# A change to a kernel

A Trainium2 kernel in raw Bass. Each change is traced through the code before it is run; then its result is given, and at the end why.

## The inputs

From the reference program:

~~~python
kernel_name = 'mk_conv_attn_hybrid_d2_conv_nhwc512_r4_d98976'
~~~

The reference program's inputs, by name, type and shape:

~~~text
x: float32 [16, 32, 32, 128]
L0_conv_qkv_w: float32 [384, 128]
L0_conv_q_bias: float32 [128]
L0_conv_v_bias: float32 [128]
L0_conv_logit_scale: float32 [16, 1, 1]
L0_conv_cpb_w1: float32 [128, 2]
L0_conv_cpb_b1: float32 [128]
L0_conv_cpb_w2: float32 [16, 128]
L0_conv_proj_w: float32 [128, 128]
L0_conv_proj_b: float32 [128]
L0_conv_norm1_g: float32 [128]
L0_conv_norm1_b: float32 [128]
L0_conv_fc1_w: float32 [512, 128]
L0_conv_fc1_b: float32 [512]
L0_conv_fc2_w: float32 [128, 512]
L0_conv_fc2_b: float32 [128]
L0_conv_norm2_g: float32 [128]
L0_conv_norm2_b: float32 [128]
L1_attn_Wqkv: float32 [128, 384]
L1_attn_Wout: float32 [128, 128]
L1_attn_bout: float32 [128]
L1_attn_conv_w: float32 [33, 1, 2, 16]
L1_ffn_gate_w: float32 [8, 128]
L1_ffn_gate_b: float32 [8]
L1_ffn_sw1: float32 [2, 512, 128]
L1_ffn_sb1: float32 [2, 512]
L1_ffn_sw2: float32 [2, 128, 512]
L1_ffn_sb2: float32 [2, 128]
L1_ffn_rw1: float32 [8, 512, 128]
L1_ffn_rb1: float32 [8, 512]
L1_ffn_rw2: float32 [8, 128, 512]
L1_ffn_rb2: float32 [8, 128]
~~~

## The kernel

This version passes the check below. Parts that the changes do not touch are left out, as marked.

~~~python
from contextlib import ExitStack
import math
import numpy as np
import concourse.bass as bass
from concourse import mybir
F32 = mybir.dt.float32
F16 = mybir.dt.float16
ALU = mybir.AluOpType
ACT = mybir.ActivationFunctionType
X = mybir.AxisListType.X
C = 128
P = 128
HW = 32
WS, SS = 8, 4
N = WS * WS
T = HW * HW
NP = T // P
NH, HD = 16, 8
# ... lines 19 to 32 left out
    def __init__(self, sem, per, by=1):
        self.sem, self.per, self.by = sem, per, by
    def at(self, turn, n):
        return turn * (self.per * self.by) + n * self.by
def window_constants():
# ... lines 38 to 51 left out
    keys = np.zeros((4, 32, 4, 4, N), np.float16)
# ... lines 53 to 65 left out
    return rel, queries.reshape(P, 4, P), keys.reshape(P, 4, 4, N), y, x
def build(nc, NB, A, out):
    _, _, _, KY, KX = window_constants()
    with ExitStack() as ctx:
# ... lines 70 to 81 left out
        x1d = nc.dram_tensor("x1_dram", [NB, T, C], F32).ap()
        mid = nc.dram_tensor("mid_dram", [NB, T, C], F32).ap()
        res = nc.dram_tensor("res_dram", [NB, T, C], F32).ap()
        psum = ctx.enter_context(nc.psum_tensor("psum", [P, 8 * 512], F32))
        def apart(eng):
            eng.sem_inc(s_apart, 1)
# ... lines 88 to 117 left out
        def phase_setup(c1, W):
            with ExitStack() as c2:
# ... lines 120 to 137 left out
                selk = keep("selk", [P, 4, 4, N], F16)
                rpbx = keep("rpbx", [P, NH // 2, N])
# ... lines 140 to 153 left out
                sig = sb("sig", [P, N, NH])
# ... lines 155 to 170 left out
                with nc.Block() as block:
# ... lines 172 to 198 left out
                    def _(ac):
                        ac.wait_ge(s_ve, 1)
                        ac.activation(ls[:], ls[:], ACT.Exp).then_inc(s_ac, 1)
# ... lines 202 to 211 left out
                        for k in range(2):
                            half = slice(64 * k, 64 * k + 64)
                            ac.activation(rpbx[half].rearrange("q h n -> q n h"),
                                          sig[half].rearrange("q n (h k) -> q n h k", k=2)[:, :, :, k], ACT.Exp, scale=16.0)\
# ... lines 216 to 255 left out
                    def _(pe):
# ... lines 257 to 259 left out
                        for m in range(N):
# ... lines 261 to 273 left out
        def phase_attention(c1, W):
# ... lines 275 to 278 left out
            wqkT, projT, g1, be1, qb2, pb2, msk, eps, mx2, selk, rpbx, vd = (
                W[k] for k in "wqkT projT g1 be1 qb2 pb2 msk eps mx2 selk rpbx vd".split())
            xw = sb("xw", [P, NP, C])
            xT = sb("xT", [P, 2, 4, 2, N])
# ... lines 283 to 287 left out
            qm = sb("qm", [P, 2, 2, 2, 2, 2, N])
            mT = sb("mT", [P, 2, P], F16)
            pT = sb("pT", [P, 2, 4, 2, 2 * N])
# ... lines 291 to 299 left out
            heads, turned = beside[:, :, 0:256], beside[:, :, 256:512]
# ... lines 301 to 305 left out
            (s_ps, mx_ok, mT_ps, mT_ok, t_ps, pr_ok, pe_ok, o_ps, rs_ok, on_ok, onT_ps, onT_ok, v_ps, v_ok, pj_ps, st_ok, mv_ok, h_ok, ve_ok, rstd_ok,
             xb_ok, x1_ok) = (psig(k) for k in (
                 "s_ps mx_ok mT_ps mT_ok t_ps pr_ok pe_ok o_ps rs_ok on_ok onT_ps onT_ok v_ps v_ok pj_ps st_ok mv_ok h_ok ve_ok rstd_ok "
# ... lines 309 to 312 left out
            class Pair:
# ... lines 314 to 320 left out
                def real(self):
                    return not isinstance(self.b, int) or 0 <= self.b < NB
# ... lines 323 to 328 left out
            def met(eng, s, q, n=1):
                if q.real():
                    eng.wait_ge(s.sem, (s.per * s.by) * NP * q.b + s.by * (s.per * q.p + n))
            def unit(eng, s, q, n=1):
                if q.real():
                    eng.wait_ge(s.sem, (s.per * s.by) * (NP // 2) * q.b + s.by * (s.per * q.u + n))
            PIECES = [1, 2] * 3 + [2, 4]
            def landed(eng, q):
                if q.real():
                    eng.wait_ge(x_in[q.p].sem, 16 * PIECES[q.p] * (q.b + 1))
            def written(eng, q):
                if q.real():
                    eng.wait_ge(stored[q.p].sem, 16 * PIECES[q.p] * (q.b + 1))
# ... lines 342 to 357 left out
                    yield slice(0, 96), cols[:, 0:96].rearrange("p (y k x) -> p k y x", k=3, x=4)
                    yield slice(96, P), cols[:, 96:P]
            def beats(eng, body):
                for s in range(-7, NP * NB + 4):
                    body(Pair(0, s))
            with nc.Block() as block:
                @block.sync
                def _(sp):
                    def load(q):
                        if q.real():
                            met(sp, xb_ok, q - 8)
                            apart(sp)
                            unit(sp, xT_ps, q - 8)
                            apart(sp)
                            for q0, n, src in pieces(q, A["x"]):
                                sp.dma_start(xw[q0:q0 + n, q.p, :], src).then_inc(x_in[q.p].sem, 16)
                    for p in range(3):
                        load(Pair(0, p))
                    def beat(s):
                        load(s + 10)
                        q = s - 3
                        if q.real():
                            met(sp, x1_ok, q)
                            apart(sp)
                            for q0, n, dst in pieces(q, x1d):
                                sp.dma_start(dst, x1[q0:q0 + n, q.p, :]).then_inc(stored[q.p].sem, 16)
                    beats(sp, beat)
                    for p in range(NP):
                        written(sp, Pair(NB - 1, p))
# ... lines 387 to 392 stand in the diff
                            met(gp, mv_ok, q)
                            apart(gp)
                            gp.tensor_tensor(rstd[:, k:k + 1], mv[:, k, 1:2], eps[:, 0:1], ALU.add).then_inc(ve_ok.sem, 1)
                            met(gp, ve_ok, q)
                            gp.tensor_tensor(rstd[:, k:k + 1], rstd[:, k:k + 1], nhalf[:, 0:1], ALU.pow)\
                                .then_inc(rstd_ok.sem, 1)
                        q = s + 3
                        if q.real():
# ... lines 401 to 411 stand in the diff
                    def value_rows(q):
                        if q.real():
                            met(ac, v_ps, q)
                            met(ac, o_ps, q - 8)
                            for k in range(2):
                                half = slice(64 * k, 64 * k + 64)
                                src = bank(5)[half, 256:512].rearrange("p (w h k d) -> p w h k d", w=2, k=2, d=HD)
                                i = ac.activation(vd[half, q.u, 2 * q.odd:2 * q.odd + 2, :, k, 0:HD], src[:, :, :, k, :], ACT.Copy)
                            i.then_inc(v_ok.sem, 1)
                    def masked(q, g):
                        if q.real():
                            ac.activation(qm[:, q.u % 2, :, g % 2, :, g // 2, :],
                                          bank(4)[:, 0:2 * P].rearrange("p (a w t) -> p a w t", a=2, w=2), ACT.Copy, scale=msk[:, g:g + 1]).then_inc(qm_ok.sem, 1)
                    def beat(s):
                        if not s.odd:
                            q = s + 6
                            if q.real():
                                unit(ac, xT_ps, q)
                                met(ac, v_ps, q - 3)
                                ac.activation(xT[:, q.u % 2], bank(5)[:, 0:2 * P].rearrange("p (a t) -> p a t", t=N).unsqueeze(2)
                                              .to_broadcast([P, 4, 2, N]), ACT.Copy).then_inc(xT_ok.sem, 1)
                            q = s + 2
                            if q.real():
                                unit(ac, tr_ps, q)
                                met(ac, t_ps, q - 3)
                                ac.activation(kT[:, q.u % 2].rearrange("p a t -> p (a t)"), bank(4)[:, 2 * P:4 * P], ACT.Copy)\
                                    .then_inc(kT_ok.sem, 1)
                            masked(q, 0)
                            masked(q, 1)
                        else:
                            q = s + 5
                            if q.real():
                                unit(ac, qk_ps, q)
                                unit(ac, tr_ps, q - 4)
                                ac.activation(qk[:, q.u % 2].rearrange("p a k c -> p (a k c)"), bank(4), ACT.Copy)\
                                    .then_inc(qk_ok.sem, 1)
                        q = s - 2
                        if q.real():
                            met(ac, onT_ps, q)
                            met(ac, pj_ps, q - 2)
                            ac.activation(onT[:, q.odd, :], bank(6)[:, 0:P], ACT.Copy).then_inc(onT_ok.sem, 1)
# ... lines 453 to 467 stand in the diff
                            unit(ac, qk_ok, q)
                            unit(ac, ss_ok, q - 2)
                            ac.activation(sq[:], qk[:, q.u % 2].rearrange("p a k c -> p (a k c)"), ACT.Square)\
                                .then_inc(sq_ok.sem, 1)
                    beats(ac, beat)
                @block.vector
                def _(ve):
                    C1, C2, ONE = 0.703952253, 2.38924456, 1.0 + 3.2e-7
                    def beat(s):
                        q = s - 2
                        if q.real():
                            met(ve, o_ps, q)
                            ve.reciprocal(rs[:], heads_out[:, :, HD]).then_inc(rs_ok.sem, 1)
                            met(ve, rs_ok, q)
                            met(ve, onT_ps, q - 2)
                            ve.tensor_tensor(on[:, q.odd, :].rearrange("p (h d) -> p h d", d=HD), heads_out[:, :, 0:HD],
                                             rs[:].unsqueeze(2).to_broadcast([P, NH, HD]), ALU.mult).then_inc(on_ok.sem, 1)
                        q = s + 1
                        if q.real():
                            met(ve, s_ps, q)
                            met(ve, mT_ps, q - 2)
                            ve.tensor_reduce(mx2[:, q.kind(), :].rearrange("p (j r) -> p j r", j=4)[:, :, 0:4],
                                             heads.rearrange("q j (g m) -> q j g m", g=4), X, ALU.max).then_inc(mx_ok.sem, 1)
                        q = s - 3
                        if q.real():
                            k = q.p % 4
                            met(ve, rstd_ok, q)
                            met(ve, xb_ok, q)
                            met(ve, h_ok, q)
# ... lines 497 to 514 left out
                        if s.odd and q.real():
# ... lines 516 to 522 left out
                            ve.tensor_tensor(q3, q3, y0.unsqueeze(2).to_broadcast([P, 4 * NH, HD]), ALU.mult)\
                                .then_inc(qn_ok.sem, 1)
                        q = s - 2
                        if q.real():
                            k = q.p % 4
                            y = bank(6)[:, P:2 * P]
                            met(ve, pj_ps, q)
                            ve.bn_stats(st[:, k, :], y).then_inc(st_ok.sem, 1)
                            met(ve, st_ok, q)
                            apart(ve)
                            ve.bn_aggr(mv[:, k, :], st[:, k, :]).then_inc(mv_ok.sem, 1)
                            met(ve, mv_ok, q)
                            ve.scalar_tensor_tensor(out=h1[:, q.odd, :], in0=y, scalar=mv[:, k, 0:1], in1=g1[:],
                                                    op0=ALU.subtract, op1=ALU.mult).then_inc(h_ok.sem, 1)
                    beats(ve, beat)
                @block.tensor
                def _(pe):
                    high = lambda a: a.bitcast(BF16).rearrange("p (n two) -> p n two", two=2)[:, :, 1]
                    def rows(j):
                        return slice(32 * j, 32 * j + 32)
                    def half(w):
                        return slice(64 * w, 64 * w + 64)
                    def scores(q):
                        unit(pe, kT_ok, q)
                        unit(pe, qm_ok, q, 4)
                        met(pe, pr_ok, q - 2)
                        met(pe, mx_ok, q - 1)
                        for w in range(2):
                            for k in range(2):
                                for j in range(4):
                                    i = pe.matmul(bank(j)[:, 64 * (2 * w + k):64 * (2 * w + k) + 64],
                                                  high(qm[rows(j), q.u % 2, q.odd, k, w].rearrange("p g t -> p (g t)")),
                                                  high(kT[rows(j), q.u % 2, q.odd, half(w)]), start=True, stop=True)
                        i.then_inc(s_ps.sem, 1)
                    def turned_scores(q):
                        met(pe, mx_ok, q + 1)
                        met(pe, mT_ok, q)
                        for w in range(2):
                            for k in range(2):
                                for j in range(4):
                                    pe.matmul(bank(j)[half(k), 256 + P * w:256 + P * w + P], selk[rows(j), q.kind(), 2 * w + k, :],
                                              mT[rows(j), q.odd, :], start=(w == 0), stop=False, skip_group_check=True)
                        for w in range(2):
                            for k in range(2):
                                for j in range(4):
                                    i = pe.matmul(bank(j)[half(k), 256 + P * w:256 + P * w + P],
                                                  kT[rows(j), q.u % 2, q.odd, half(w)],
                                                  qm[rows(j), q.u % 2, q.odd, k, w].rearrange("p g t -> p (g t)"),
                                                  start=False, stop=(w == 1), skip_group_check=True)
                        i.then_inc(t_ps.sem, 1)
                    def sums(q):
                        met(pe, pe_ok, q)
                        met(pe, v_ok, q)
                        met(pe, on_ok, q - 1)
                        met(pe, mT_ok, q + 2)
                        for j in range(4):
                            for g in range(2):
                                for w in range(2):
                                    h = 2 * j + g
                                    i = pe.matmul(bank(7)[half(w), 2 * (HD + 1) * h:2 * (HD + 1) * (h + 1)],
                                                  pT[:, q.odd, j, w, N * g:N * g + N],
                                                  vd[:, q.u, 2 * q.odd + w, h].rearrange("p k d -> p (k d)"), start=True, stop=True)
                        i.then_inc(o_ps.sem, 1)
                    def value_rows(q):
                        if q.real():
                            unit(pe, xT_ok, q)
                            met(pe, v_ok, q - 1)
                            for w in range(2):
                                i = pe.matmul(bank(5)[:, 256 + C * w:256 + C * w + C],
# ... lines 592 to 594 left out
                    def beat(s):
                        if (s + 1).real():
                            scores(s + 1)
                        if s.odd:
                            q = s + 5
                            if q.real():
# ... lines 601 to 603 left out
                                for a in range(2):
                                    o = bank(4)[:, 2 * C * a:2 * C * a + 2 * C]
                                    x = xT[:, q.u % 2, 2 * a:2 * a + 2].rearrange("p w r t -> p (w r t)")[:, N:3 * N]
# ... lines 607 to 656 left out
        def phase_mlp(W):
            TURNS = NB // 2
            assert NB % 2 == 0
            with ExitStack() as c1:
# ... lines 661 to 670 left out
                rstd = sb("f_rstd", [P, 4])
                x_in = [signal(f"f_x_in{k}", 1, 16) for k in range(4)]
                stored = [signal(f"f_stored{k}", 1, 16) for k in range(4)]
                tr_ps, hi_ok, lo_ok, ve_ok, rstd_ok, xb_ok = (
                    signal("f_" + k, 1) for k in "tr_ps hi_ok lo_ok ve_ok rstd_ok xb_ok".split())
                h_ps, gl_ok, o_ps, st_ok, mv_ok, g_ok, x_ok = (
                    signal("f_" + k, 4) for k in "h_ps gl_ok o_ps st_ok mv_ok g_ok x_ok".split())
                class Group:
                    def __init__(self, g, k):
                        self.g, self.k = (g + k // 4 if k // 4 or isinstance(g, int) else g), k % 4
                        self.r = self.k % 2
                    def real(self):
                        return not isinstance(self.g, int) or 0 <= self.g < TURNS
                    def __add__(self, d):
                        return Group(self.g, self.k + d)
                    def __sub__(self, d):
                        return self + -d
                    def rows(self, dram):
                        return dram[self.g * 2 + self.k // 2].rearrange("(t p) c -> p t c", p=P)\
                            [:, 4 * (self.k % 2):4 * (self.k % 2) + 4, :]
                def met(eng, s, q, n=1):
                    if q.real():
                        eng.wait_ge(s.sem, (s.per * s.by * 4) * q.g + s.by * (s.per * q.k + n))
                def chunk(eng, s, q, f):
                    met(eng, s, q + f // FC, f % FC + 1)
                def landed(eng, q):
                    if q.real():
                        eng.wait_ge(x_in[q.k].sem, 16 * (q.g + 1))
                def groups(eng, body):
# ... lines 700 to 706 stand in the diff
                        body(Group(TURNS - 1, k))
                    body(Group(TURNS, 0))
                with nc.Block() as block:
                    @block.sync
                    def _(sp):
                        def load(q):
                            if q.real():
                                p = q - 4
                                if p.real():
                                    sp.wait_ge(stored[p.k].sem, 16 * (p.g + 1))
                                    apart(sp)
                                sp.dma_start(xm[:, q.k], q.rows(x1d)).then_inc(x_in[q.k].sem, 16)
                        load(Group(0, 0))
                        def group(s):
                            load(s + 2)
                            q = s - 1
                            if q.real():
                                met(sp, x_ok, q, 4)
                                apart(sp)
                                sp.dma_start(q.rows(mid), xm[:, q.k]).then_inc(stored[q.k].sem, 16)
                        groups(sp, group)
                        for k in range(4):
                            sp.wait_ge(stored[k].sem, 16 * TURNS)
                    @block.gpsimd
                    def _(gp):
                        def group(s):
                            if s.real():
                                landed(gp, s)
                                met(gp, tr_ps, s)
                                apart(gp)
                                gp.tensor_tensor(xm[:, s.k], xm[:, s.k], be2[:].unsqueeze(1).to_broadcast([P, 4, C]), ALU.add)\
# ... lines 738 to 748 left out
                    def _(ac):
                        def group(s):
                            for f in range(FC):
                                if s.real():
                                    met(ac, h_ps, s, f + 1)
                                    chunk(ac, o_ps, s - 1, f)
# ... lines 755 to 763 left out
                    def _(ve):
                        def group(s):
# ... lines 766 to 778 left out
                            if q.real():
                                met(ve, o_ps, q, 4)
# ... lines 781 to 801 left out
                    def _(pe):
# ... lines 803 to 821 left out
                        def output(q, f):
                            if q.real():
                                if f == 0:
                                    met(pe, g_ok, q - 2, 4)
                                    pe.matmul(bank(4 + q.r), ones16[0:64, :], fb2[:].unsqueeze(1).to_broadcast([64, 4, C]),
# ... lines 827 to 831 left out
                                i.then_inc(o_ps.sem, 1)
# ... lines 833 to 839 left out
        def phase_landmarks(lnT, klA, xA, xTA, yA, stR, stC):
            assert NB % 2 == 0
            TURNS = NB // 2
            with ExitStack() as c1:
# ... lines 844 to 865 left out
                st_ok, mv_ok, xn_ok = (signal("l_" + k, NP) for k in ("st_ok", "mv_ok", "xn_ok"))
                var_ok, rstd_ok, lnT_ok, kl_ps, s2_ps, d2_ok, e2_ok, m2_ok, x_ok, xT_ps, xT_ok, xkeep_ok = (
                    signal("l_" + k, 1) for k in ("var_ok rstd_ok lnT_ok kl_ps s2_ps d2_ok e2_ok m2_ok x_ok xT_ps xT_ok "
                                                  "xkeep_ok").split())
                lt_ps, lt_ok, kT_ps, kT_ok, v_ps, v_ok, bar_ok, r2_ok = (
                    signal("l_" + k, 2) for k in "lt_ps lt_ok kT_ps kT_ok v_ps v_ok bar_ok r2_ok".split())
                kl_ok = signal("l_kl_ok", 3)
                s3_ps, m3_ok, n3_ok, p3_ok, p3T_a, p3T_v, y_ps, r3_ok = (
                    signal("l_" + k, 1) for k in "s3_ps m3_ok n3_ok p3_ok p3T_a p3T_v y_ps r3_ok".split())
                p3T_ps, y_ok = signal("l_p3T_ps", 2), signal("l_y_ok", 2)
                class Step:
                    def __init__(self, g, k):
                        self.g, self.k = (g + k // 8 if k // 8 or isinstance(g, int) else g), k % 8
                        self.h = self.k % 4
                        self.odd = self.k // 4
                    def real(self):
                        return not isinstance(self.g, int) or 0 <= self.g < TURNS
                    def __add__(self, d):
                        return Step(self.g, self.k + d)
                    def __sub__(self, d):
                        return self + -d
                    def image(self):
                        return self.g * 2 + self.odd
                def met(eng, s, q, n=1):
                    if q.real():
                        eng.wait_ge(s.sem, (s.per * s.by * 8) * q.g + s.by * (s.per * q.k + n))
                def known(eng, s, q, n=1):
                    if q.real():
                        eng.wait_ge(s.sem, (s.per * s.by * 2) * q.g + s.by * (s.per * q.odd + n))
                def steps(eng, body):
# ... lines 896 to 902 stand in the diff
                        body(Step(TURNS - 1, k))
                def stages(j):
                    x = j + 6
                    return x, x - 4, x + 4, x.h
                with nc.Block() as block:
# ... lines 908 to 914 stand in the diff
                    @block.gpsimd
                    def _(gp):
                        def step(j):
                            x, y, z, stage = stages(j)
                            if stage == 0 and y.real():
                                known(gp, x_ok, y)
                                gp.tensor_copy(xA[:, y.image(), :], e2[:].rearrange("p h j -> p (h j)"))\
                                    .then_inc(xkeep_ok.sem, 1)
                            if stage == 1 and x.real():
                                known(gp, lt_ok, x, 2)
                                gp.tensor_copy(lnT[:, x.image(), :], lt[:]).then_inc(lnT_ok.sem, 1)
                            if stage == 2 and z.real():
                                known(gp, var_ok, z)
                                gp.tensor_tensor(rstd[:], rstd[:], nhalf[:, 0:NP], ALU.pow).then_inc(rstd_ok.sem, 1)
                        steps(gp, step)
                    @block.scalar
                    def _(ac):
                        def step(j):
                            x, y, z, stage = stages(j)
                            if j.real():
                                met(ac, p3T_ps, j, 1)
                                met(ac, y_ps, j - 1)
                                ac.activation(p3T[:, 0:4, :].rearrange("p a c -> p (a c)"), bank(4), ACT.Copy)\
                                    .then_inc(p3T_a.sem, 1)
                            q = j + 1
                            if q.real():
                                met(ac, n3_ok, q)
                                met(ac, p3T_ps, q - 2, 2)
                                ac.activation(p3[:, q.k % 2, :], banks(2 * (q.k % 2), 2), ACT.Exp, bias=n3[:, q.h:q.h + 1],
                                              accum_out=sum3[:, q.h:q.h + 1]).then_inc(p3_ok.sem, 1)
                            if stage == 0 and y.real():
                                known(ac, d2_ok, y)
                                ac.activation(e2[:], e2[:], ACT.Exp).then_inc(e2_ok.sem, 1)
# ... lines 948 to 963 left out
                    def _(ve):
                        def step(j):
# ... lines 966 to 970 left out
                            if stage == 2 and x.real():
# ... lines 972 to 974 left out
                                ve.tensor_tensor(qlm[x.odd][:], bank(7)[:, LM:2 * LM].unsqueeze(1).to_broadcast([P, AH, LM]),
                                                 headmask[:].unsqueeze(2).to_broadcast([P, AH, LM]), ALU.mult)\
                                    .then_inc(kl_ok.sem, 1)
                            if stage == 3 and x.real():
# ... lines 979 to 983 left out
                                ve.tensor_tensor(e2[:], s2, m2[:].unsqueeze(2).to_broadcast([P, 4, LM]), ALU.subtract)\
# ... lines 985 to 1003 left out
                            if stage == 0 and y.real():
# ... lines 1005 to 1009 left out
                                ve.tensor_tensor(e2[:], e2[:], r2[:].unsqueeze(2).to_broadcast([P, 4, LM]), ALU.mult)\
# ... lines 1011 to 1129 left out
                        steps(pe, step)
        def phase_pinv(xA, xTA, yA, zA, stR, stC):
            G = min(4, NB)
            with ExitStack() as c1:
                def sb(name, shape, dt=F32):
                    return c1.enter_context(nc.sbuf_tensor(name, shape, dt))
                i64 = sb("p_i64", [P, 3, LM])
                mxs = sb("p_mx", [P, 2])
                mrow = sb("p_mrow", [1, 4])
                cc = sb("p_c", [P, 1])
                xts = sb("p_xts", [LM, G, 4 * P])
                xs = sb("p_xs", [P, G, 4 * LM])
                ay = sb("p_ay", [P, G, 4, LM + AD])
                tm = sb("p_t", [P, G, 4, LM])
                s_i = sem("p_s_i")
                s_ik = sem("p_s_ik")
                s_m = sem("p_s_m")
                s_mt = sem("p_s_mt")
                s_row = sem("p_s_row")
                s_cb = sem("p_s_cb")
                s_c = sem("p_s_c")
                xt_in, x_in, y_in = signal("p_xt_in", G), signal("p_x_in", G), signal("p_y_in", G)
                prod = signal("p_prod", G * (3 * ITERS + 2))
                a_ok = signal("p_a_ok", G * (ITERS + 1))
                t_ok = signal("p_t_ok", G * 3 * ITERS)
                z_ok = signal("p_z_ok", G)
                GROUPS = NB // G
                first = lambda g: isinstance(g, int) and g == 0
                last = lambda g: isinstance(g, int) and g == GROUPS - 1
# ... lines 1159 to 1165 stand in the diff
                def slot(n, i):
                    return (n % 2) * 4 + i
                with nc.Block() as block:
                    @block.sync
                    def _(sp):
                        sp.dma_start(i64[:, 0, :], A["i64"]).then_inc(s_i, 16)
                    @block.gpsimd
                    def _(gp):
                        def group(g):
                            for i in range(G):
                                if not first(g):
                                    gp.wait_ge(z_ok.sem, z_ok.at(g - 1, i + 1))
                                gp.tensor_copy(ay[:, i, :, LM:LM + AD],
                                               yA[:, g * G + i, :].rearrange("p (h d) -> p h d", h=4)).then_inc(y_in.sem, 1)
                                gp.tensor_copy(xs[:, i, :], xA[:, g * G + i, :]).then_inc(x_in.sem, 1)
                        groups(gp, group)
                    @block.scalar
                    def _(ac):
                        def bring(g):
                            for i in range(G):
                                if not first(g):
                                    ac.wait_ge(prod.sem, prod.at(g - 1, i + 1))
                                ac.activation(xts[:, i, :], xTA[:, g * G + i, :], ACT.Copy).then_inc(xt_in.sem, 1)
                        def group(g):
                            if not last(g):
                                bring(g + 1)
                        bring(0)
                        groups(ac, group)
                    @block.vector
                    def _(ve):
# ... lines 1196 to 1213 left out
                        def group(g):
                            def ident_minus(i, k, n):
                                ps = bank(slot(n, i))[:, 0:4 * (LM + AD)].rearrange("p (h j) -> p h j", h=4)[:, :, 0:LM]
                                eye = i64[:, k, :].unsqueeze(1).to_broadcast([P, 4, LM])
# ... lines 1218 to 1226 left out
                            for i in range(G):
                                ve.wait_ge(a_ok.sem, a_ok.at(g, i + 1))
                                ve.tensor_tensor(tm[:, i], i64[:, 0, :].unsqueeze(1).to_broadcast([P, 4, LM]),
# ... lines 1230 to 1296 left out
        def phase_mix(lnT, klA, zA, posA, wts):
            assert NB % 2 == 0
            TURNS = NB // 2
            with ExitStack() as c1:
# ... lines 1301 to 1356 left out
                mv_ok, xn_ok = signal("m_mv_ok", NP), signal("m_xn_ok", NP)
                gate = signal("m_gate", 15)
                pos_ps, run_ok, idx_ok, hi16_ok, xtok_ok = (
                    signal("m_" + k, 1) for k in "pos_ps run_ok idx_ok hi16_ok xtok_ok".split())
                pos = signal("m_pos", 5)
                sent = [signal(f"m_sent{k}", 2 * NP, 16) for k in range(2)]
                s_ps, mx_ok, d_ok, e_ok, eT_ps, eT_ok, o_ps, r_ok, on_ok, onT_ps, onT_ok, w_ps, t2_ok, st_ok = (
                    signal("m_" + k, 1) for k in "s_ps mx_ok d_ok e_ok eT_ps eT_ok o_ps r_ok on_ok onT_ps onT_ok w_ps t2_ok "
                                                 "st_ok".split())
                class Tile:
                    def __init__(self, g, k):
                        self.g, self.k = (g + k // 16 if k // 16 or isinstance(g, int) else g), k % 16
                        self.t = self.k % NP
                        self.odd = self.k // NP
                        self.r = self.k % 2
                    def real(self):
                        return not isinstance(self.g, int) or 0 <= self.g < TURNS
                    def __add__(self, d):
                        return Tile(self.g, self.k + d)
                    def __sub__(self, d):
                        return self + -d
                    def image(self):
                        return self.g * 2 + self.odd
                def met(eng, s, q):
                    if q.real():
                        eng.wait_ge(s.sem, (s.by * 16) * q.g + s.by * (q.k + 1))
                def known(eng, s, q, n=1):
                    if q.real():
                        eng.wait_ge(s.sem, (s.per * s.by * 2) * q.g + s.by * (s.per * q.odd + n))
                def tiles(eng, body):
# ... lines 1387 to 1393 stand in the diff
                        body(Tile(TURNS - 1, k))
                    for k in range(2 * NP):
                        body(Tile(TURNS, k))
                LOADS = ((tri, "tri"), (bout, "bout"), (b2r, "b2r"), (b2s, "b2s"), (tri16, "tri16"),
                         (ebase, "ebase"), (rconst, "rconst"), (rid16, "rid16"))
                with nc.Block() as block:
                    @block.sync
                    def _(sp):
                        for dst, name in LOADS:
                            sp.dma_start(dst[:], A[name]).then_inc(m_load, 16)
                        def step(j):
                            x, w = j + NP, j - 2 * NP
                            if j.t == 1 and x.real():
                                met(sp, t2_ok, j - 2)
                                apart(sp)
                                known(sp, tb_ok, x - NP)
                                apart(sp)
                                sp.dma_start(t_in[x.odd][:], mid[x.image()].rearrange("(t p) c -> p t c", p=P))\
                                    .then_inc(t_land.sem, 16)
                            if j.t == 2 and w.real():
                                known(sp, r_out, w)
                                apart(sp)
                                sp.dma_start(res[w.image()].rearrange("(t p) c -> p t c", p=P), rest[:])\
                                    .then_inc(stored.sem, 16)
                        tiles(sp, step)
                        sp.wait_ge(stored.sem, stored.at(NB, 0))
                    @block.gpsimd
                    def _(gp):
                        n = 0
                        for k in range(2):
# ... lines 1424 to 1433 left out
                        def step(j):
# ... lines 1435 to 1451 left out
                            if j.t == 2 and w.real():
                                known(gp, b_ok, w, 2)
                                gp.tensor_tensor(rest[:], rest[:], b2s[:, 0, :].unsqueeze(1).to_broadcast([P, NP, C]), ALU.add)\
                                    .then_inc(r_out.sem, 1)
                            if j.t == 3 and x.real():
                                known(gp, t_land, x)
                                gp.tensor_tensor(t_in[x.odd][:], t_in[x.odd][:], bout[:].unsqueeze(1).to_broadcast([P, NP, C]),
# ... lines 1459 to 1484 left out
                        for k in range(2):
                            gp.wait_ge(sent[k].sem, sent[k].at(TURNS, 0))
                    @block.scalar
                    def _(ac):
                        def step(j):
                            x, y, w = j + NP, j - NP, j - 2 * NP
                            if j.real():
                                met(ac, eT_ps, j)
                                met(ac, o_ps, j - 2)
# ... lines 1494 to 1501 left out
                            if q.real():
                                met(ac, d_ok, q)
                                ac.activation(e1[:, q.r], e1[:, q.r], ACT.Exp).then_inc(e_ok.sem, 1)
# ... lines 1505 to 1526 left out
                            if j.t == 5 and y.real():
                                known(ac, gate, y, 3)
                                ac.activation(lg[:], lg[:], ACT.Exp).then_inc(ex_ok.sem, 1)
                        tiles(ac, step)
                    @block.vector
                    def _(ve):
# ... lines 1533 to 1535 left out
                        def soft(q):
# ... lines 1537 to 1541 left out
                            ve.tensor_tensor(e1[:, q.r], s, m1[:, q.r, :].unsqueeze(2).to_broadcast([P, AH, LM]),
                                             ALU.subtract).then_inc(d_ok.sem, 1)
                        def normed(q):
                            met(ve, o_ps, q)
# ... lines 1546 to 1549 left out
                            ve.tensor_tensor(on[:, q.r, :].rearrange("p (h d) -> p h d", h=AH), o[:, :, 0:AD],
                                             r1[:, q.r, :].unsqueeze(2).to_broadcast([P, AH, AD]), ALU.mult)\
# ... lines 1552 to 1559 left out
                        def gate_logits(y):
                            known(ve, lg_ps, y)
                            ve.tensor_tensor(lg[:], bank(1)[:, 0:NP * NE].rearrange("p (t e) -> p t e", e=NE),
                                             gb[:].unsqueeze(1).to_broadcast([P, NP, NE]), ALU.add).then_inc(gate.sem, 1)
# ... lines 1564 to 1566 left out
                            ve.tensor_tensor(lg[:], lg[:], lm[:].unsqueeze(2).to_broadcast([P, NP, NE]), ALU.subtract)\
                                .then_inc(gate.sem, 1)
                        def gate_compare(y):
# ... lines 1570 to 1574 left out
                            ve.tensor_tensor(lg[:], lg[:], lm[:].unsqueeze(2).to_broadcast([P, NP, NE]), ALU.mult)\
                                .then_inc(gate.sem, 1)
                            known(ve, gate, y, 6)
                            for t in range(NP):
                                other = lg[:, t, :].unsqueeze(1).to_broadcast([P, NE, NE])
                                own = lg[:, t, :].unsqueeze(2).to_broadcast([P, NE, NE])
# ... lines 1581 to 1584 left out
                        def gate_choose(y):
                            known(ve, gate, y, 8)
                            ve.tensor_tensor(eq[:].rearrange("p t a b -> p t (a b)"), eq[:].rearrange("p t a b -> p t (a b)"),
                                             tri[:].rearrange("p a b -> p (a b)").unsqueeze(1).to_broadcast([P, NP, NE * NE]),
# ... lines 1589 to 1603 left out
                            ve.tensor_tensor(wprod[:].rearrange("p k t e -> p k (t e)"),
                                             sel[:].rearrange("p k t e -> p k (t e)"),
                                             lg[:].rearrange("p t e -> p (t e)").unsqueeze(1).to_broadcast([P, 2, NP * NE]),
# ... lines 1607 to 1609 left out
                        def positions(w):
                            known(ve, pos_ps, w)
                            ve.tensor_tensor(pb[:], bank(6)[:, 256:256 + NP * NE].rearrange("p (t e) -> p t e", e=NE),
                                             ebase[:].unsqueeze(1).to_broadcast([P, NP, NE]), ALU.add).then_inc(pos.sem, 1)
                            ve.tensor_reduce(red[:], mk16[:].rearrange("p t e -> p e t"), X, ALU.add).then_inc(pos.sem, 1)
                            known(ve, pos, w, 1)
                            ve.tensor_tensor(prod[:].rearrange("p k t e -> p k (t e)"),
                                             sel[:].rearrange("p k t e -> p k (t e)"),
                                             pb[:].rearrange("p t e -> p (t e)").unsqueeze(1).to_broadcast([P, 2, NP * NE]),
# ... lines 1619 to 1630 left out
                        def step(j):
# ... lines 1632 to 1654 left out
                            if j.t == 2 and x.real():
                                ve.tensor_tensor(klm[x.odd][:], klA[:, x.image(), :].unsqueeze(1).to_broadcast([P, AH, LM]),
                                                 headmask[:].unsqueeze(2).to_broadcast([P, AH, LM]), ALU.mult)\
# ... lines 1658 to 1675 left out
                    def _(pe):
                        pe.wait_ge(m_load, 16 * len(LOADS))
                        def step(j):
# ... lines 1679 to 1715 left out
                            if j.t == 1 and w.real():
# ... lines 1717 to 1728 left out
                                pe.matmul(at.rearrange("p (t e) -> p t e", e=NE), ones16[:],
                                          run16[:].unsqueeze(1).to_broadcast([P, NP, NE]), start=False, stop=True,
# ... lines 1731 to 1733 left out
                            if j.real():
# ... lines 1735 to 1741 left out
                                i.then_inc(o_ps.sem, 1)
# ... lines 1743 to 1769 left out
        def phase_experts(lnT, posA, wts):
            NRC = NR * FC
            NQ = 2 * NB
            NC = NRC + NQ * 2 * FC
            with ExitStack() as c1:
# ... lines 1775 to 1791 left out
                idx = sb("e_idx", [P, NB, 2 * NP], mybir.dt.int32)
# ... lines 1793 to 1795 left out
                off = sb("e_off", [P, NB * 2 * NP])
                posY = sb("e_posY", [P, NB * 2 * NP])
# ... lines 1798 to 1828 left out
                with nc.Block() as block:
# ... lines 1830 to 1906 left out
                    def _(ve):
# ... lines 1908 to 1913 left out
                        ve.tensor_tensor(es[:], rconst[:, 2:2 + 2 * NE].rearrange("p (k e) -> p k e", k=2),
                                         cnt[:].unsqueeze(1).to_broadcast([P, 2, NE]), ALU.mult).then_inc(prep, 1)
# ... lines 1916 to 1934 left out
                        ve.tensor_tensor(more[:], cnt[:].unsqueeze(2).to_broadcast([P, NE, 32]),
                                         rconst[:, 2 + 2 * NE + NR:].unsqueeze(1).to_broadcast([P, NE, 32]), ALU.is_gt)\
# ... lines 1937 to 2075 left out
        lnT = sb("lnT", [P, NB, T])
        klA = sb("klA", [P, NB, LM])
        zA = sb("zA", [P, NB, 4 * AD])
        with ExitStack() as c2:
            def sb2(name, shape):
                return c2.enter_context(nc.sbuf_tensor(name, shape, F32))
            xA = sb2("xA", [P, NB, 4 * LM])
            xTA = sb2("xTA", [LM, NB, 4 * P])
            stR = sb2("stR", [P, NB, 4])
            stC = sb2("stC", [LM, NB, AH])
# ... lines 2086 to 2089 left out
        posA = sb("posA", [P, NB, 2 * NP])
        wts = sb("wts", [P, NB, 2 * NP])
# ... lines 2092 to 2098 left out
    I = {k: np.asarray(v) for k, v in inp.items()}
# ... lines 2100 to 2146 left out
def kernel(**inputs):
# ... lines 2148 to 2153 left out
    NB = arrays["in_x"].shape[0]
    out = nc.dram_tensor("out_dram", (NB, T, C), F32, kind="ExternalOutput").ap()
    build(nc, NB, A, out)
    r = run_bass_kernel_spmd(nc, [arrays], core_ids=[0])
    return r.results[0]["out_dram"].reshape(NB, HW, HW, C)
~~~

## The check

Each version is built for the chip and then run in the instruction-level simulator with its race detector on. The run must end, and the outputs must be finite and agree with the reference within bounds. A version can fail by a data race, a semaphore race, a deadlock, NaN or inf, wrong values, a read of memory that it has not written, or a refusal by the build. The simulator fills memory that was never written with NaN and refuses most reads of bytes that still belong to an earlier tile.

## Change 1, to the kernel above

~~~diff
--- before.py
+++ after.py
@@ -387,6 +387,11 @@
                 @block.gpsimd
                 def _(gp):
                     def beat(s):
+                        if s.real():
+                            met(gp, pr_ok, s)
+                            p = pT[:, s.odd]
+                            e = rpbx[:].rearrange("p (j g) n -> p j (g n)", j=4).unsqueeze(2).to_broadcast([P, 4, 2, 2 * N])
+                            gp.tensor_tensor(p, p, e, ALU.mult).then_inc(pe_ok.sem, 1)
                         q = s - 2
                         if q.real():
                             k = q.p % 4
@@ -401,11 +406,6 @@
                             landed(gp, q)
                             written(gp, q - 8)
                             gp.tensor_tensor(x1[:, q.p, :], xw[:, q.p, :], be1[:], ALU.add).then_inc(xb_ok.sem, 1)
-                        if s.real():
-                            met(gp, pr_ok, s)
-                            p = pT[:, s.odd]
-                            e = rpbx[:].rearrange("p (j g) n -> p j (g n)", j=4).unsqueeze(2).to_broadcast([P, 4, 2, 2 * N])
-                            gp.tensor_tensor(p, p, e, ALU.mult).then_inc(pe_ok.sem, 1)
                     beats(gp, beat)
                 @block.scalar
                 def _(ac):
@@ -453,15 +453,15 @@
                         if not s.odd:
                             masked(s + 2, 2)
                             masked(s + 2, 3)
-                        if s.real():
-                            met(ac, t_ps, s)
-                            met(ac, o_ps, s - 2)
-                            ac.activation(pT[:, s.odd].rearrange("p j w n -> p j (w n)"), turned, ACT.Exp).then_inc(pr_ok.sem, 1)
                         q = s + 1
                         if q.real():
                             met(ac, mT_ps, q)
                             met(ac, t_ps, q - 2)
                             ac.activation(mT[:, q.odd, :], maxima, ACT.Copy).then_inc(mT_ok.sem, 1)
+                        if s.real():
+                            met(ac, t_ps, s)
+                            met(ac, o_ps, s - 2)
+                            ac.activation(pT[:, s.odd].rearrange("p j w n -> p j (w n)"), turned, ACT.Exp).then_inc(pr_ok.sem, 1)
                         value_rows(s + 6)
                         q = s + 5
                         if s.odd and q.real():
@@ -700,7 +700,7 @@
                     for k in range(-1, 4 * min(2, TURNS - 1)):
                         body(Group(0, k))
                     if TURNS > 3:
-                        with eng.Fori(2, TURNS - 1) as g:
+                        for g in range(2, TURNS - 1):
                             for k in range(4):
                                 body(Group(g, k))
                     for k in range(4):
@@ -896,7 +896,7 @@
                     for k in range(-8, 8):
                         body(Step(0, k))
                     if TURNS > 2:
-                        with eng.Fori(1, TURNS - 1) as g:
+                        for g in range(1, TURNS - 1):
                             for k in range(8):
                                 body(Step(g, k))
                     for k in range(8 if TURNS > 1 else 0):
@@ -908,7 +908,7 @@
                     @block.sync
                     def _(sp):
                         sp.dma_start(t_in[:], mid[0].rearrange("(t p) c -> p t c", p=P)).then_inc(t_land.sem, 16)
-                        with sp.Fori(1, NB) as b:
+                        for b in range(1, NB):
                             sp.wait_ge(lt_ps.sem, lt_ps.at(b, 0))
                             apart(sp)
                             sp.dma_start(t_in[:], mid[b].rearrange("(t p) c -> p t c", p=P)).then_inc(t_land.sem, 16)
@@ -1159,7 +1159,7 @@
                 def groups(eng, body):
                     body(0)
                     if GROUPS > 2:
-                        with eng.Fori(1, GROUPS - 1) as g:
+                        for g in range(1, GROUPS - 1):
                             body(g)
                     if GROUPS > 1:
                         body(GROUPS - 1)
@@ -1387,7 +1387,7 @@
                     for k in range(-NP, 16 * min(2, TURNS - 1)):
                         body(Tile(0, k))
                     if TURNS > 3:
-                        with eng.Fori(2, TURNS - 1) as g:
+                        for g in range(2, TURNS - 1):
                             for k in range(16):
                                 body(Tile(g, k))
                     for k in range(16):
~~~

### Trace

1. Hunks in order.
 - gpsimd beat: the `pT[:, s.odd]` multiply (waits `pr_ok(s)`, increments `pe_ok`) moves ahead of the rstd pair (`s-2`) and the `x1` add (`s+3`).
 - scalar beat: the `mT(s+1)` copy (waits `mT_ps(s+1)`, `t_ps(s-1)`) moves ahead of the `pT(s)` exp (waits `t_ps(s)`, `o_ps(s-2)`).
 - MLP `groups`, landmarks `steps`, landmarks sync load, pinv `groups`, mix `tiles`: `Fori` becomes Python `range`, same bounds.

2. gpsimd: can the multiply, now first, block something it needs? `pr_ok(s)` needs `t_ps(s)`, which needs `mx_ok(s+1)`. Vector makes that in beat s, after `on(s-2)` and after beat s-1's `x1(s-4)`, which needs `rstd_ok(s-4)` from gpsimd beat s-2. It also needs `xb_ok(s-4)`, from beat s-7. The sync queue needs `xb_ok(s+2)` for `load(s+10)`, from gpsimd beat s-1. None of these is the later half of gpsimd beat s. Closed for the printed waits.

3. gpsimd hazards. At s=5 the multiply touches `pT[:,1]`, the rstd pair column 3, the add `x1[:,0]`. The buffers are disjoint, so order among them carries no data. The pair keeps `met(gp, ve_ok, q)` between its two instructions. Did another engine use `pe_ok(s)` as proof of `xb(s+3)`? Vector waits `xb_ok` itself and sync waits `xb_ok` for q-8, so the printed users do not.
 The rstd column is reused after four tiles: the write for s-2 waits `mv_ok(s-2)`, which vector issues in beat s after its read for s-6 in beat s-3. That pair of accesses is untouched by the move.

4. scalar memory. The mT copy writes `mT[:, q.odd]`, last read by turned scores of q-2; `met(ac, t_ps, q - 2)` travels with it. The exp writes `pT[:, s.odd]`, last read by sums of s-2; `met(ac, o_ps, s - 2)` travels too. For s=4: mT slot 1 after `t_ps(3)`, pT slot 0 after `o_ps(2)`. Both hold.

5. Did `mT_ok(s+1)` formerly imply that the exp of s had left banks 0..3, and does PE rely on it? `turned_scores(s+1)` waits `mT_ok(s+1)` but also `mx_ok(s+2)`. That needs `s_ps(s+2)`, and `scores(s+2)` waits `pr_ok(s)` through `met(pe, pr_ok, q - 2)`. So the exp read finishes before either PE write to those banks. `sums(s-1)` waits `mT_ok(s+1)`, but its pT data are covered by `pe_ok(s-1)` and it writes bank 7. The vector reduction of s+2 likewise waits `s_ps(s+2)`. The PSUM rule of the Trainium skill, that different engines must be kept apart per bank and quadrant, stays met here.

6. Deadlock: scalar now waits `mT_ps(s+1)` before it issues exp(s). The transpose of s+1 must not sit on PE behind a wait for `pr_ok(s)` or `pe_ok(s)`. The `sums(s)` candidate needs `mT_ok(s+2)`, so in any live order it follows the transpose of s+2. The other candidate is `scores(s+2)`, first in PE beat s+1. If the transpose of s+1 stood after it, a cycle would form: `scores(s+2)` waits `pr_ok(s)`, exp(s) follows mT(s+1), which waits for that transpose. The transpose lines are left out. The printed indices fit a place in PE beat s: vector produces `mx_ok(s+1)` and scalar consumes `mT_ps(s+1)` in beat s, and `turned_scores(s)` already waits `mx_ok(s+1)`. Not proven, but no printed line puts it later.

7. First trips: scalar beat -1 copies mT(0) after `mT_ps(0)`; exp(-1) is not real. Beat 0 copies mT(1), then exp(0). The `t_ps(-1)` wait is skipped. Last tile L: `q=L+1` is not real, so exp(L) runs as before.

8. Unrolled loops. MLP covers `Group(0,-1..7)`, then g=2..TURNS-2, then TURNS-1: no turn is skipped. Mix has the same form, and landmarks start at 1 after `Step(0,-8..7)`. `real()` on ints 2..TURNS-2 stays true for `s+2`, `q-4` and `j-2*NP`, matching the register case. For g=2, `Group(2,0)-4` gives g=1, k=0.
 In pinv, g=1..GROUPS-2 gives `first` and `last` false, so `bring(g + 1)` runs as before.
 The sync load at b=1 waits `lt_ps.at(1,0)=2`; `mid[b]` has the form of `mid[0]`. Wait values are unchanged in every phase.

9. The printed waits order every moved access, and the unrolled trips match. The riskiest access is the early mT copy, closed by `met(ac, t_ps, q - 2)`, with bank reuse closed by `met(pe, pr_ok, q - 2)`. What remains is the unseen transpose position of step 6, which could only give a deadlock. The forecast is a pass.

Verdict before the run: it passes the check (chance of passing: 77 in 100).

### Result

The version failed with a data race.

~~~text
PsumBankConflict: PSUM bank conflict (core 0): PE WRITE(psum) and the earlier Activation READ(psum) both use PSUM bank 0, partitions 0-31, and nothing orders them: the earlier instruction is Activation instruction #1155 and engine PE is only synchronized with Activation instructions through #1154.
Prior Instruction I-5632 : ACT Activation wait:S[w_o_ps]>=125 out=[dt.float32@pT_set:[[2048, 128], [1, 1024]]] in=[dt.float32@psum_set+256:[[4096, 128], [512, 4], [1, 256]], 0, 1, 0] func=ActivationFunctionType.Exp  update:S[w_pr_ok]++1
Current Instruction I-21796 :  PE Matmult wait:S[w_mT_ok]>=128 out=[dt.float32@psum_set+256:[[4096, 64], [1, 128]]] in=[dt.float16@mT_set+128:[[256, 32], [1, 128]], dt.float16@selk_set+768:[[1024, 32], [1, 64]]] start_tensor_calc=True stop_tensor_calc=False tile_size=(32, 64) tile_position=(0, 0) 
~~~

## Trying a fix

The message sets PE's first `selk` matmul, after `w_mT_ok` >= 128, against Activation #1155, an Exp reading the turned half of bank 0 after `w_o_ps` >= 125. With `met` counting p + 1 within an image, these are `turned_scores(127)` and exp(126). Step 5 relies on `mx_ok(128)` and `scores(128)` to bring in `pr_ok(126)`. If 127 is the last tile, as the missing order implies, neither is real: `met` skips the wait and no scores are issued. Before the change, `mT_ok(127)` followed exp(126) on scalar; moving the mT copy ahead removed that proof. A repair must make PE wait for exp(q-1). A direct `pr_ok` wait in `turned_scores` keeps the new scalar order. The other printed writers of banks 0 to 3, in `scores`, already wait `pr_ok`.

~~~diff
--- before.py
+++ after.py
@@ -556,4 +556,5 @@
                         i.then_inc(s_ps.sem, 1)
                     def turned_scores(q):
+                        met(pe, pr_ok, q - 1)
                         met(pe, mx_ok, q + 1)
                         met(pe, mT_ok, q)
~~~

The wait for `pr_ok(126)` asks for 127 and puts exp(126) before the last turned matmuls. For earlier tiles `scores(q + 1)` already waits for the same count. Exp(126) needs `t_ps(126)` and `o_ps(124)`, which the old `mT_ok(127)` also required, so no new cycle should arise. The next `pr_ok` increment needs `t_ps(q)`, hence follows the wait. Left-out users of `mT_ok` and the unrolled later phases remain the risk. Chance of passing: 88 in 100.

The patched version passed the check.

The run confirms that `met(pe, pr_ok, q - 1)` supplies the missing order and opens no deadlock; the patched version was not run on a chip. It cures the fault: for earlier tiles the order already held through `scores(q + 1)`, so only the last tile's turned matmuls lose an overlap with the preceding exp, which was unsafe. The change is kept in full. No single hunk is proven alone, and no other printed place needs the same wait.

## Why change 1 failed

The deciding rule is on the PSUM page of the Trainium skill: two engines that touch one bank and quadrant need an order between them, whichever columns they use. Before the change, scalar issued the exp of s ahead of the `mT` copy of s + 1, so the last tile's `mT_ok` covered the exp's read as well as the copy. A chip would be exposed to `PSUM_COLLISION` and to overwritten scores.

The trace in hindsight. Step 5 went wrong. It asked the right question, whether `mT_ok(s+1)` had covered the exp of s, then closed it with `mx_ok(s+2)` and with `scores(s+2)` through `met(pe, pr_ok, q - 2)`. Both exist only if tile s+2 is real, which was assumed and not checked. `met` does nothing unless `q.real()`, and PE calls `scores(s + 1)` only under `if (s + 1).real()`. These lines are printed, and with any `NB` the last tile drops them.

Step 7 tried the last trip but looked only at scalar beat L, not at beat L-1, where the copy for L precedes exp(L-1). Step 9 repeated the error by naming `met(pe, pr_ok, q - 2)` as the closing line. Step 6's open deadlock question is answered by the patched version, which keeps the new scalar order and passes. Its argument about `sums(s)` does not have the gap of step 5: `met(pe, mT_ok, q + 2)` is skipped for the last two tiles, but in `sums(L-2)` it still waits `mT_ok(L)`, which places the transpose of L ahead of `sums(L-1)`. Step 4 holds.

To carry over. When two instructions on one queue of a software pipeline are swapped, list what the later one's semaphore used to imply. Then re-check each replacement wait on the last tile, where waits and calls guarded by `real()` for the next tile vanish.
